# A change to a kernel

A Trainium2 kernel in raw Bass. Each change is traced through the code before it is run; then its result is given, and at the end why.

## The inputs

The reference program's inputs, by name, type and shape:

~~~text
x: float32 [6250, 128]
src: int32 [106250]
dst: int32 [106250]
edge_weight: float32 [106250]
L0_gnn_W1: float32 [257, 128]
L0_gnn_b1: float32 [128]
L0_gnn_W2: float32 [128, 128]
L0_gnn_b2: float32 [128]
L0_gnn_U1: float32 [256, 128]
L0_gnn_c1: float32 [128]
L0_gnn_U2: float32 [128, 128]
L0_gnn_c2: float32 [128]
L1_gnn_factors: float32 [6250, 128]
L1_gnn_Wm: float32 [256, 128]
L1_gnn_bm: float32 [128]
L1_gnn_Wc: float32 [256, 128]
L1_gnn_bc: float32 [128]
L2_gnn_W: float32 [4, 128, 32]
L2_gnn_a_l: float32 [4, 32]
L2_gnn_a_r: float32 [4, 32]
L3_gnn_W_in: float32 [2, 128, 128]
L3_gnn_W_out: float32 [2, 128, 128]
~~~

## The kernel

This version passes the check below. Parts that the changes do not touch are left out, as marked.

~~~python
from contextlib import ExitStack
import concourse.bass as bass
from concourse import mybir
P = 128
E = 106250
N = 6250
F = 128
HEADS = 4
HID = F // HEADS
EB = 512
CT = EB // P
NB = -(-E // EB)
NB += -NB % CT
EP = NB * EB
# ... lines 15 to 20 stand in the diff
NR = -(-N // P)
CLEARED = (0, 16, 32)
GROUP_TILES = [min(CT, NR - g * CT) for g in range(NG)]
SLOTS = 4
RING = 8
STRETCH = 8
START_TURN = 8
DEEP = 4
assert NB % (2 * STRETCH) == 0 and STRETCH * CT * 4 == P
BIG = 3.0e38
# ... lines 31 to 35 left out
I32 = mybir.dt.int32
U8 = mybir.dt.uint8
# ... lines 38 to 60 left out
def gnn_program(nc, a, out):
# ... lines 62 to 66 left out
    def sem(name):
        return ctx.enter_context(nc.semaphore(name))
    def dram(name, shape, dt=F32):
        return nc.dram_tensor(name, shape, dt, kind="Internal").ap()
    with ctx:
        meta_d = dram("edge_meta", [3, EP], BF16)
        rank_d = dram("edge_rank", [1, EP], U8)
        weight_d = dram("edge_weight_padded", [1, EP])
        dst_d = dram("dst_rows", [T, P])
        last_first_d = dram("tile_last_first", [1, T], BF16)
# ... lines 77 to 88 left out
        ident = sb("ident", [P, P])
        x_nm = sb("x_nm", [P, NT, F])
        xT = sb("xT", [P, NP])
        src_cols = sb("src_cols", [P, T], I32)
        rank_cols = sb("rank_cols", [P, T])
        need_i = [sb(f"need_i{j}", [1, NG], I32) for j in range(3)]
        first_dst = sb("first_dst", [P, TC], I32)
# ... lines 96 to 107 left out
        gath_all = sb("gath", [P, 2 * STRETCH, CT, F + HEADS])
        gath = [gath_all[:, s, :, :] for s in range(2 * STRETCH)]
# ... lines 110 to 141 left out
        bank = [ps(f"bank{k}") for k in range(8)]
# ... lines 143 to 145 left out
        v_done = sem("v_done")
# ... lines 147 to 198 left out
        def part(q, s, unroll, n):
            lo = q * (unroll * n) + s * n
            return slice(lo, lo + n) if isinstance(q, int) else bass.ds(lo, n)
        with ExitStack() as pctx:
            def psb(name, shape, dt=F32):
                return pctx.enter_context(nc.sbuf_tensor(name, shape, dt))
            used = {"gath": 0, "x": 0}
            def carve(where, shape, dt=F32):
                n = shape[0] * (shape[1] if len(shape) > 1 else 1)
                words = n // {BF16: 2, U8: 4}.get(dt, 1)
                flat = gath_all[:, :, :, :].rearrange("p s c f -> p (s c f)") if where == "gath" else x_nm[:, :, :].rearrange("p t f -> p (t f)")
                t = flat[:, used[where]:used[where] + words]
# ... lines 211 to 228 stand in the diff
            node_i = psb("node_i", [P, NT], I32)
            node_f = psb("node_f", [P, NT])
            tail = psb("tail", [1, P])
            tiles = psb("tiles", [P, NT])
            tiles_i = psb("tiles_i", [P, NT], I32)
            inside = psb("inside", [P, NT])
            start_f = psb("start_f", [P, NT])
            end_f = psb("end_f", [P, NT])
            lone = psb("lone", [P, NT])
            need_f = psb("need_f", [1, NG])
            start_t = psb("start_t", [NT, P])
            end_t = psb("end_t", [NT, P])
            found = xT[:, :].rearrange("p (t k) -> p t k", k=P)
# ... lines 242 to 249 stand in the diff
            found_in = [sem(f"prep_found_in{g}") for g in range(4)]; start_ready = psem("prep_start_ready"); start_out = psem("prep_start_out")
            start_written = psem("prep_start_written"); end_in = sem("prep_end_in"); back_ready = psem("prep_back_ready")
            weights_in = psem("weights_in"); heads_ready = psem("prep_heads_ready"); dst_ready = psem("prep_dst_ready"); scores_ready = psem("prep_scores_ready")
            wm_in = psem("wm_in"); fac_in = [psem(f"fac_in{s}") for s in range(SLOTS)]
            fac_last = same[0]; fac_last_ready = psem("fac_last_ready")
# ... lines 255 to 284 stand in the diff
                                   (w2[:, :], a["L0_gnn_W2"]), (b2[:, :], a["L0_gnn_b2"].partition_broadcast(P)),
                                   (u1[:, :, :], a["L0_gnn_U1"].rearrange("(t p) n -> p t n", p=P)),
                                   (c1[:, :], a["L0_gnn_c1"].rearrange("(p o) -> p o", o=1)),
# ... lines 288 to 293 left out
                                   (ar[:, :], a["L2_gnn_a_r"].rearrange("k h -> (k h)").partition_broadcast(P)),
                                   (w_in[:, :, :], a["L3_gnn_W_in"].rearrange("t p n -> p t n")),
                                   (w_out[:, :, :], a["L3_gnn_W_out"].rearrange("t p n -> p t n"))):
# ... lines 297 to 314 stand in the diff
                    sp.dma_start(x_nm[:, 0:whole, :], a["x"][0:whole * P, :].rearrange("(t p) f -> p t f", p=P)).then_inc(n_load, 16)
                    sp.dma_start(x_nm[0:N - whole * P, whole, :], a["x"][whole * P:N, :]).then_inc(n_load, 16)
                    for free, n in ((n_agg_free, 2), (n_rows_free, 2), (n_x_bank_free, 1), (n_bank_free[7], 1), (n_bank_free[5], 1), (n_bank_free[3], 1),
# ... lines 318 to 326 left out
                    sp.sem_inc(start_written, -32)
                    sp.dma_start(end_t[:, :], start_d[0, 1:NP + 1].rearrange("(t p) -> t p", p=P)).then_inc(end_in, 16)
                    sp.wait_ge(scores_ready, 1)
# ... lines 330 to 335 stand in the diff
                def _(act):
                    act.wait_ge(zero_ready, 1)
                    act.sem_inc(zero_ready, -1)
                    act.sem_inc(fac_bank_free, 1)
# ... lines 340 to 352 stand in the diff
                            act.sem_inc(fac_last_ready, -1)
                            act.dma_start(fac_last[0:N % EB, 0, :], fac[N - N % EB:N, :]).then_inc(fac_in[s], 16)
                        else:
                            act.dma_start(recv[s][:, :, :], fac[part(q, s, SLOTS, EB), :].rearrange("(t p) f -> p t f", p=P)).then_inc(fac_in[s], 16)
                    def keep_turned(q, s):
                        act.wait_ge(fac_turned, 1)
                        act.sem_inc(fac_turned, -1)
                        act.activation(hid[s % 2][:, :], bank[5 + s % 2][:, :], ACT.Copy).then_inc(facT, 1)
                    def store(q, s):
                        if not (isinstance(q, int) and q == 0 and s < 2):
# ... lines 363 to 366 left out
                        act.activation(rows[s % 2][:, :, 0:F], bank[7][:, :].rearrange("p (t f) -> p t f", f=F), ACT.Copy).then_inc(a_done, 1)
                        act.wait_ge(a_done, 1)
                        act.sem_inc(a_done, -1)
# ... lines 370 to 377 stand in the diff
                    act.wait_ge(fac_bank_free, 1)
# ... lines 379 to 388 stand in the diff
                    pool.memset(tail[:, :], float(EP)).then_inc(p_done, 1)
                    pool.iota(node_i[:, :], pattern=[[P, NT]], base=0, channel_multiplier=1).then_inc(p_done, 1)
                    pool.iota(count_i[:, :], pattern=[[1, P]], base=0, channel_multiplier=0).then_inc(p_done, 1)
                    pool.memset(below_all[:, :], 1.0).then_inc(p_done, 1)
                    pool.wait_ge(p_done, 9)
                    pool.sem_inc(p_done, -9)
                    pool.sem_inc(filled, 1)
                    pool.affine_select(out=ident[:, :], in_=ident[:, :], compare_op=ALU.not_equal, fill=1.0, base=0,
                                       pattern=[[-1, P]], channel_multiplier=1).then_inc(ident_done, 1)
                    pool.affine_select(out=over_head[:, :], in_=over_head[:, :], compare_op=ALU.not_equal, fill=1.0, base=0,
# ... lines 399 to 406 stand in the diff
                        for t in range(quarter[g], quarter[g + 1]):
                            pool.indirect_dma_start(out=found[:, t, :], out_offset=None, in_=dst_d[:, :],
                                                    in_offset=bass.IndirectOffsetOnAxis(ap=tiles_i[:, t:t + 1], axis=0)).then_inc(found_in[g], 16)
                @block.vector
                def _(v):
                    def chain(ins):
                        ins.then_inc(v_done, 1)
                        v.wait_ge(v_done, 1)
                        v.sem_inc(v_done, -1)
                    chain(v.memset(zeros[:, :], 0.0))
                    v.sem_inc(zero_ready, 1)
                    chain(v.memset(fac_last[:, :, :], 0.0))
                    v.sem_inc(fac_last_ready, 1)
                    chain(v.memset(x_nm[:, N // P:NT, :], 0.0))
                    for s in range(2):
                        chain(v.memset(scan[s][:, :], 0.0))
                    chain(v.memset(zero_c[:, :], 0.0))
                    chain(v.memset(low_c[:, :], -BIG))
# ... lines 425 to 448 stand in the diff
                    v.sem_inc(hot_made, 1)
                    v.wait_ge(turned, 1)
                    v.sem_inc(turned, -1)
                    chain(v.tensor_copy(count_f[0:NT, 0:1], bank[3][0:NT, P:P + 1]))
                    chain(v.scalar_tensor_tensor(upto[0:NT, :], upto[0:NT, :], count_f[0:NT, 0:1], bank[3][0:NT, 0:P], ALU.add, ALU.subtract))
                    v.sem_inc(hot_made, 1)
                    v.wait_ge(turned, 1)
                    v.sem_inc(turned, -1)
# ... lines 457 to 487 stand in the diff
                    chain(v.reduce_sum(head_of[:, :], ones_at.rearrange("p t h -> p h t"), mybir.AxisListType.X))
                    v.sem_inc(heads_ready, 1)
                    v.wait_ge(turned, 1)
                    v.sem_inc(turned, -1)
                    chain(v.tensor_copy(head_ofT[:, :], bank[4][0:HEADS, 0:P]))
                    v.wait_ge(weights_in, 16 * 18)
                    for m, w in enumerate((al, ar)):
                        by_head = w[:, :].rearrange("p (h d) -> p h d", h=HEADS)
                        chain(v.tensor_tensor(by_head, by_head, wh[:, :, :], ALU.mult))
                        chain(v.reduce_sum(w_score[:, m, :], by_head, mybir.AxisListType.X))
                    v.sem_inc(scores_ready, 1)
                    def count_inside(lo, hi, g):
                        v.wait_ge(found_in[g], 16 * (hi - lo))
                        v.sem_inc(v_done, 1)
                        with v.Fori(lo // 2, hi // 2) as q:
# ... lines 503 to 518 left out
                    v.wait_ge(turned, 1)
                    v.sem_inc(turned, -1)
                    chain(v.tensor_copy(start_t[:, :], bank[2][0:NT, 0:P]))
                    v.sem_inc(start_out, 1)
                    v.wait_ge(turned, 1)
                    v.sem_inc(turned, -1)
# ... lines 525 to 529 left out
                    chain(v.tensor_tensor(inv_deg[:, :], inv_deg[:, :], mask[:, :], ALU.mult))
                    chain(v.tensor_scalar(end_f[:, :], end_f[:, :], -1.0, 0.0, ALU.add, ALU.max))
                    chain(v.tensor_copy(end_i[:, :], end_f[:, :]))
                    chain(v.tensor_scalar(node_f[:, :], node_f[:, :], float(EP), None, ALU.add))
                    chain(v.tensor_tensor(lone[:, :], start_f[:, :], node_f[:, :], ALU.subtract))
                    chain(v.tensor_tensor(lone[:, :], lone[:, :], mask[:, :], ALU.mult))
                    chain(v.tensor_tensor(lone[:, :], lone[:, :], node_f[:, :], ALU.add))
                    chain(v.tensor_copy(start_i[:, :], lone[:, :]))
                    for at in (start_i, end_i):
                        v.tensor_scalar(node_i[:, :], at[:, :], P - 1, 2, ALU.bitwise_and, ALU.logical_shift_left).then_inc(v_done, 1)
                        v.tensor_scalar(tiles_i[:, :], at[:, :], 7, CT - 1, ALU.logical_shift_right, ALU.bitwise_and).then_inc(v_done, 1)
# ... lines 541 to 543 left out
                        chain(v.tensor_scalar(at[:, :], at[:, :], -EB, None, ALU.bitwise_and))
                        chain(v.tensor_tensor(at[:, :], at[:, :], node_i[:, :], ALU.bitwise_or))
                @block.tensor
                def _(pe):
# ... lines 548 to 555 stand in the diff
                    pe.matmul(bank[3][0:NT, P:P + 1], below_all[:, :], upto[0:NT, P - 1:P], start=True, stop=True).then_inc(turned, 1)
                    pe.wait_ge(hot_made, 1)
                    pe.sem_inc(hot_made, -1)
# ... lines 559 to 570 stand in the diff
                    pe.wait_ge(wm_in, 16)
                    pe.sem_inc(wm_in, -16)
                    def turn(q, s):
                        pe.wait_ge(fac_in[s], 16)
                        pe.sem_inc(fac_in[s], -16)
                        t = fac_last if isinstance(q, int) and q * SLOTS + s == NG - 1 else recv[s]
                        for c in range(CT):
                            ins = pe.transpose(bank[5 + s % 2][:, c * P:(c + 1) * P], t[:, c, :], ident[:, :])
                        ins.then_inc(fac_turned, 1)
                    def product(q, s):
# ... lines 581 to 584 left out
                        for c in range(CT):
                            ins = pe.matmul(bank[7][:, c * P:(c + 1) * P], hid[s % 2][:, c * P:(c + 1) * P], wm[:, 1, :], start=True, stop=True)
                        ins.then_inc(fac_tab, 1)
                    for i in range(NG + 1):
# ... lines 589 to 592 left out
                        if i == START_TURN:
                            pe.wait_ge(start_ready, 1)
                            pe.sem_inc(start_ready, -1)
                            pe.transpose(bank[2][0:NT, 0:P], start_f[:, :], ident[:, :]).then_inc(turned, 1)
                        if i == START_TURN + 1:
                            pe.wait_ge(end_in, 16)
                            pe.sem_inc(end_in, -16)
                            pe.transpose(bank[3][:, 0:NT], end_t[:, :], ident[0:NT, 0:NT]).then_inc(turned, 1)
                    pe.wait_ge(turn_free, 2)
                    pe.sem_inc(turn_free, -2)
# ... lines 603 to 623 left out
        def node_phase(k):
# ... lines 625 to 648 left out
            def tiles(q, s):
                lo = (2 * q + s) * CT
# ... lines 651 to 653 left out
            def gpsimd(pool):
# ... lines 655 to 681 left out
                if makes_recv:
                    pool.wait_ge(n_recv_all, 1)
                    pool.sem_inc(n_recv_all, -1)
                    for c in range(TC):
                        pool.indirect_dma_start(out=first_scores[:, c, :] if k == 2 else firsts[c // CT][:, c % CT, :], out_offset=None, in_=(score_d if k == 2 else recv_d)[:, :],
                                                in_offset=bass.IndirectOffsetOnAxis(ap=first_dst[:, c:c + 1], axis=0)).then_inc(firsts_got, 16)
# ... lines 688 to 690 left out
            def sync(sp):
# ... lines 692 to 702 left out
                def store_out(q, s):
# ... lines 704 to 709 left out
                    if whole < CT and N % P:
                        sp.dma_start(out[N - N % P:N, :], x_nm[0:N % P, N // P, :]).then_inc(out_done, 16)
                work = [(0, store_table)] * (to_d is not None) + [(0, store_receivers)] * makes_recv + [(0, store_out)] * (k == 5)
                if k == 1:
                    for h in range(HEADS):
                        for t, m in ((bar_c, 1), (first_c, 2)):
                            sp.dma_start(t[h::HEADS, :, :], meta_d[m, :].rearrange("(b t e) -> t b e", t=RT, e=P)).then_inc(t_marks, 16)
                    sp.dma_start(last_bar[:, :], last_first_d[0, :].partition_broadcast(HEADS)).then_inc(t_marks, 16)
                    per = T * HEADS // P
                    sp.dma_start(first_score_d[0:EP, :].rearrange("(p r) f -> p (r f)", p=P).rearrange("p (r f) -> p r f", f=P),
                                 low_c[:, :].unsqueeze(1).to_broadcast([P, per, P])).then_inc(cleared, 16)
                if k == 2:
                    flat = att_scan_d[EP - CLEARED[2] * EB:EP, :].rearrange("(p r) f -> p (r f)", p=P)
                    sp.dma_start(flat.rearrange("p (r f) -> p r f", f=P), zero_c[:, :].unsqueeze(1).to_broadcast([P, CLEARED[2] * CT * (F + HEADS) // P, P])).then_inc(cleared, 16)
                if work:
                    straight(NG, 2, *work)
                if k == 0:
                    sp.dma_start(scan_d[EP - CLEARED[1] * EB:EP, :].rearrange("(p r) f -> p r f", p=P),
                                 zero_c[:, :].unsqueeze(1).to_broadcast([P, CLEARED[1] * CT, F])).then_inc(cleared, 16)
# ... lines 729 to 731 left out
                if k == 5:
                    sp.wait_ge(out_done, 16 * (NG + (N % EB > P)))
            def vector(v):
                def chain(ins, n=1):
                    ins.then_inc(v_done, 1)
                    v.wait_ge(v_done, n)
                    v.sem_inc(v_done, -n)
# ... lines 739 to 803 left out
                def normalize(q, s):
# ... lines 805 to 809 left out
                    for c in range(w):
                        v.tensor_scalar(x[:, c, :], y[:, c, :], mv[s][:, c, 0:1], rstd[:, c:c + 1], ALU.subtract, ALU.mult).then_inc(v_done, 1)
# ... lines 812 to 849 left out
                if k in (3, 4):
                    for s in range(2):
                        left = (NG + 1 - s) // 2 if k == 3 else 1
                        v.wait_ge(n_stored[s], 16 * left)
                        v.sem_inc(n_stored[s], -16 * left)
# ... lines 855 to 860 left out
                def chain(ins):
                    ins.then_inc(a_done, 1)
                    act.wait_ge(a_done, 1)
                    act.sem_inc(a_done, -1)
# ... lines 865 to 964 left out
        def edge_phase(k):
# ... lines 966 to 972 left out
            def gpsimd(pool):
                def gather(q, s):
# ... lines 975 to 979 left out
                    for c in range(CT):
                        t = (q * RING + s) * CT + c
                        pool.indirect_dma_start(out=landed[s][:, c, 0:width], out_offset=None, in_=table[:, :],
                                                in_offset=bass.IndirectOffsetOnAxis(ap=src_cols[:, t:t + 1], axis=0)).then_inc(gathered[s], 16)
# ... lines 984 to 988 left out
            def sync(sp):
# ... lines 990 to 999 left out
                def load(q, s):
                    sp.wait_ge(e_meta_free, 1)
                    sp.sem_inc(e_meta_free, -1)
                    if s % 2 == 0:
                        sp.wait_ge(e_rank_free, 1)
                        sp.sem_inc(e_rank_free, -1)
                        sp.dma_start(rank_pair[s // 2][:, :], rank_d[0, part(q, s // 2, SLOTS // 2, 2 * EB)].partition_broadcast(P)).then_inc(rank_in[s // 2], 16)
                    sp.dma_start(meta[s][:, :], meta_d[1, part(q, s, SLOTS, EB)].partition_broadcast(P)).then_inc(meta_in[s], 16)
# ... lines 1008 to 1053 left out
            def scalar(act):
                def chain(ins):
                    ins.then_inc(a_done, 1)
                    act.wait_ge(a_done, 1)
                    act.sem_inc(a_done, -1)
# ... lines 1059 to 1083 left out
                def load(q, s):
# ... lines 1085 to 1087 left out
                    act.dma_start(meta[r][:, :], meta_d[0, part(q, s, RING, EB)].partition_broadcast(P)).then_inc(meta_in[r], 16)
# ... lines 1089 to 1098 left out
                def chain(ins):
                    ins.then_inc(v_done, 1)
                    v.wait_ge(v_done, 1)
                    v.sem_inc(v_done, -1)
# ... lines 1103 to 1132 left out
        def mean_phase(k):
# ... lines 1134 to 1137 left out
            def gpsimd(pool):
                for i in range(NB):
# ... lines 1140 to 1142 left out
                    for c in range(CT):
                        t = i * CT + c
                        pool.indirect_dma_start(out=gath[s][:, c, 0:F], out_offset=None, in_=table[:, :],
                                                in_offset=bass.IndirectOffsetOnAxis(ap=src_cols[:, t:t + 1], axis=0)).then_inc(gathered[s], 16)
            def sync(sp):
                def load_marks(j):
                    if j >= 2:
                        sp.wait_ge(e_scan, base + (j - 1) * RING)
                    sp.dma_start(marks[j % 2], meta_d[0, j * RING * EB:(j + 1) * RING * EB].partition_broadcast(P)).then_inc(meta_in[j % 2], 16)
# ... lines 1152 to 1195 left out
            def vector(v):
                for i in range(NB):
# ... lines 1198 to 1206 left out
                    v.tensor_tensor_scan(sums[i % DEEP][:, :], go_on, pre_ps[i % DEEP][:, :], sums[(i - 1) % DEEP][:, EB - 1:EB], ALU.mult, ALU.add).then_inc(e_scan, 1)
# ... lines 1208 to 1210 left out
        def relation_phase():
# ... lines 1212 to 1220 left out
            def sync(sp):
# ... lines 1222 to 1230 left out
                def load(q, s):
                    sp.wait_ge(e_recv_free, 1)
                    sp.sem_inc(e_recv_free, -1)
                    if s % 2 == 0:
                        sp.wait_ge(e_rank_free, 1)
                        sp.sem_inc(e_rank_free, -1)
                        sp.dma_start(rank_pair[s // 2][:, :], rank_d[0, part(q, s // 2, SLOTS // 2, 2 * EB)].partition_broadcast(P)).then_inc(rank_in[s // 2], 16)
                    sp.dma_start(meta[s][0:1, :], meta_d[0:1, part(q, s, SLOTS, EB)]).then_inc(recv_in[s], 16)
# ... lines 1239 to 1275 left out
                def chain(ins):
                    ins.then_inc(a_done, 1)
                    act.wait_ge(a_done, 1)
                    act.sem_inc(a_done, -1)
# ... lines 1280 to 1305 left out
            def vector(v):
# ... lines 1307 to 1310 left out
                def chain(ins):
                    ins.then_inc(v_done, 1)
                    v.wait_ge(v_done, 1)
                    v.sem_inc(v_done, -1)
                def same_receiver(q, s):
# ... lines 1316 to 1320 left out
                    v.tensor_tensor(same_ring[s][:, :, :], rank[s][:, :].rearrange("p (c e) -> p c e", e=P),
                                    rank_cols[:, part(q, s, SLOTS, CT)].unsqueeze(2).to_broadcast([P, CT, P]), ALU.is_equal).then_inc(e_same, 1)
# ... lines 1323 to 1337 left out
        def attention_phase():
            U, SB = 2 * STRETCH, STRETCH
# ... lines 1340 to 1342 left out
            def gpsimd(pool):
                def gather(q, s):
                    pool.wait_ge(t_gath_free, 1)
                    pool.sem_inc(t_gath_free, -1)
                    for c in range(CT):
                        t = (q * U + s) * CT + c
                        pool.indirect_dma_start(out=gath[s][:, c, :], out_offset=None, in_=att_d[:, :],
                                                in_offset=bass.IndirectOffsetOnAxis(ap=src_cols[:, t:t + 1], axis=0)).then_inc(t_gathered[s], 16)
# ... lines 1351 to 1367 left out
            def tensor(pe):
                pe.wait_ge(over_made, 1)
                pe.sem_inc(over_made, -1)
                def turn_receivers(q, s):
# ... lines 1372 to 1376 left out
                    pe.transpose(hold_ps[:, 0:P], score_in[b][:, :, :].rearrange("p b f -> p (b f)"), ident[:, :]).then_inc(t_er, 1)
                def stretch(q, s):
# ... lines 1379 to 1385 left out
                    pe.transpose(cb[:, 0:P], send_c[:, :], ident[:, :]).then_inc(t_scoreT, 1)
# ... lines 1387 to 1403 left out
                    pe.transpose(cb[:, 0:P], sum_c[:, :], ident[:, :]).then_inc(t_sumT, 1)
# ... lines 1405 to 1421 left out
            def scalar(act):
                def chain(ins):
                    ins.then_inc(a_done, 1)
                    act.wait_ge(a_done, 1)
                    act.sem_inc(a_done, -1)
# ... lines 1427 to 1456 left out
                def keep_rows(q, s):
# ... lines 1458 to 1464 left out
                    lo = (s % SB) * CT * HEADS
# ... lines 1466 to 1474 left out
            def vector(v):
# ... lines 1476 to 1478 left out
                def chain(ins):
                    ins.then_inc(v_done, 1)
                    v.wait_ge(v_done, 1)
                    v.sem_inc(v_done, -1)
                v.wait_ge(t_marks, 16 * (2 * HEADS + 1))
                v.sem_inc(t_marks, -(16 * (2 * HEADS + 1)))
                def hold(q, s):
                    if s % SB != 4:
                        return
                    bar = bar_c[:, part(q, s // SB, 2, 1), :].rearrange("p o e -> p (o e)")
# ... lines 1489 to 1492 left out
                def stretch(q, s):
# ... lines 1494 to 1496 left out
                    bar, first = bar_c[:, part(q, b, 2, 1), :].rearrange("p o e -> p (o e)"), first_c[:, part(q, b, 2, 1), :].rearrange("p o e -> p (o e)")
# ... lines 1498 to 1551 left out
                def weigh(q, s):
                    lo = (s % SB) * CT * HEADS
# ... lines 1554 to 1566 left out
        def run(*programs):
            with nc.Block() as block:
                @block.gpsimd
                def _(pool):
# ... lines 1571 to 1573 left out
                def _(sp):
# ... lines 1575 to 1577 left out
                def _(pe):
# ... lines 1579 to 1581 left out
                def _(act):
# ... lines 1583 to 1585 left out
                def _(v):
# ... lines 1587 to 1619 left out
~~~

## The check

Each version is built for the chip and then run in the instruction-level simulator with its race detector on. The run must end, and the outputs must be finite and agree with the reference within bounds. A version can fail by a data race, a semaphore race, a deadlock, NaN or inf, wrong values, a read of memory that it has not written, or a refusal by the build. The simulator fills memory that was never written with NaN and refuses most reads of bytes that still belong to an earlier tile.

## Change 1, to the kernel above

~~~diff
--- before.py
+++ after.py
@@ -15,6 +15,9 @@
 T = EP // P
 TC = -(-T // P)
 TL = T - (TC - 1) * P
+TQ = 8
+PP = T // TQ
+assert T % TQ == 0 and 96 < PP <= P
 NG = -(-N // EB)
 NT = NG * CT
 NP = NT * P
@@ -211,18 +214,19 @@
                 used[where] += words
                 t = t if dt == F32 else t.bitcast(dt)
                 return t.rearrange("p (a b) -> p a b", b=shape[1]) if len(shape) > 1 else t
-            dst_r, src_r = carve("x", [TC, P], I32), carve("x", [TC, P], I32)
-            prev_r = psb("prev_r", [P, TC], I32)
-            prev_f = psb("prev_f", [P, TC])
-            goes, bar, first_b = (carve("x", [TC, P], BF16) for _ in range(3))
-            rank_b = carve("x", [TC, P], U8)
-            begins = carve("x", [TC, P])
-            dst_f, src_f, rank_f = carve("gath", [TC, P]), carve("gath", [TC, P]), carve("gath", [TC, P])
+            dst_r, src_r = carve("x", [TQ, P], I32), carve("x", [TQ, P], I32)
+            prev_r = psb("prev_r", [P, 1], I32)
+            prev_f = psb("prev_f", [P, 1])
+            lasts_b = psb("lasts_b", [P, TQ], BF16)
+            goes, bar, first_b = (carve("x", [TQ, P], BF16) for _ in range(3))
+            rank_b = carve("x", [TQ, P], U8)
+            begins = carve("x", [TQ, P])
+            dst_f, src_f, rank_f = carve("gath", [TQ, P]), carve("gath", [TQ, P]), carve("gath", [TQ, P])
             zeros = carve("gath", [EP * F // P // (2 * NG)])
-            of_last = carve("gath", [TC * (NT + P) // 2])
+            of_last = carve("gath", [TQ * (NT + P) // 2])
             of_last = of_last.bitcast(BF16)
-            high_hot, low_hot = (t.rearrange("p (c b) -> p c b", c=TC) for t in (of_last[:, 0:TC * NT], of_last[:, TC * NT:TC * (NT + P)]))
-            split_i, split_f = (carve("gath", [2, TC], t) for t in (I32, F32))
+            high_hot, low_hot = (t.rearrange("p (c b) -> p c b", c=TQ) for t in (of_last[:, 0:TQ * NT], of_last[:, TQ * NT:TQ * (NT + P)]))
+            split_i, split_f = (carve("gath", [2, TQ], t) for t in (I32, F32))
             upto = carve("gath", [P])
             junk = (carve("gath", [P]), small[:, 0, :])
             count_i, count_f, below_all = psb("count_i", [P, P], I32), psb("count_f", [P, P]), psb("below_all", [NT, NT])
@@ -242,8 +246,8 @@
             quarter = (0, 12, 26, 40, NT)
             def psem(name):
                 return pctx.enter_context(nc.semaphore(name))
-            filled = psem("prep_filled"); zeroed = psem("prep_zeroed"); zero_ready = psem("prep_zero_ready")
-            loaded = psem("prep_loaded"); ident_done = sem("ident_done")
+            filled = psem("prep_filled"); zeroed = [psem(f"prep_zeroed{b}") for b in range(2)]; zero_ready = psem("prep_zero_ready")
+            loaded = psem("prep_loaded"); firsts_in = psem("prep_firsts_in"); ident_done = sem("ident_done")
             marked = psem("prep_marked"); written = psem("prep_written"); turned = psem("prep_turned")
             rows_f_ready = psem("prep_rows_f_ready"); p_done = psem("p_done"); turn_free = psem("prep_turn_free")
             dst_written = psem("prep_dst_written"); hot_made = psem("prep_hot_made"); tiles_ready = psem("prep_tiles_ready")
@@ -255,30 +259,30 @@
             fac_turned = psem("fac_turned"); fac_tab = psem("fac_tab")
             facT = psem("facT"); fac_bank_free = psem("fac_bank_free")
             fac_stored = [psem(f"fac_stored{s}") for s in range(2)]
-            full = (TC - 1) * P
-            rest = E // P - full
-            left = E % P
+            run = TQ * P
+            left = E - (PP - 1) * run
+            def flat(t):
+                return t.rearrange("p c k -> p (c k)")
             with nc.Block() as block:
                 @block.sync
                 def _(sp):
                     sp.wait_ge(filled, 3)
                     sp.sem_inc(filled, -3)
                     for r, t in ((dst_r, a["dst"]), (src_r, a["src"])):
-                        sp.dma_start(r[:, 0:TC - 1, :], t[0:full * P].rearrange("(c p k) -> p c k", p=P, k=P)).then_inc(loaded, 16)
-                        sp.dma_start(r[0:rest, TC - 1, :], t[full * P:(full + rest) * P].rearrange("(p k) -> p k", k=P)).then_inc(loaded, 16)
-                        sp.dma_start(r[rest:rest + 1, TC - 1, 0:left], t[E - left:E].rearrange("(p k) -> p k", p=1)).then_inc(loaded, 16)
+                        sp.dma_start(flat(r)[0:PP - 1, :], t[0:E - left].rearrange("(p k) -> p k", k=run)).then_inc(loaded, 16)
+                        sp.dma_start(flat(r)[PP - 1:PP, 0:left], t[E - left:E].rearrange("(p k) -> p k", p=1)).then_inc(loaded, 16)
                     with nc.allow_non_contiguous_dma("one word of each tile"):
+                        sp.dma_start(prev_r[1:PP, :], a["dst"][0:E - left].rearrange("(p k) -> p k", k=run)[:, run - 1:run]).then_inc(loaded, 16)
                         for c in range(TC):
-                            lo, n = (1, P - 1) if c == 0 else (0, P if c < TC - 1 else rest + 1)
-                            first = (c * P + lo - 1) * P
-                            sp.dma_start(prev_r[lo:lo + n, c:c + 1],
-                                         a["dst"][first:first + n * P].rearrange("(p k) -> p k", k=P)[:, P - 1:P]).then_inc(loaded, 16)
+                            n = P if c < TC - 1 else E // P - c * P
+                            sp.dma_start(first_dst[0:n, c:c + 1], a["dst"][c * P * P:(c * P + n) * P].rearrange("(p k) -> p k", k=P)[:, 0:1]).then_inc(firsts_in, 16)
+                        if E % P:
+                            n = E // P - (TC - 1) * P
+                            sp.dma_start(first_dst[n:n + 1, TC - 1:TC], a["dst"][E - E % P:E - E % P + 1].rearrange("(p k) -> p k", p=1)).then_inc(firsts_in, 16)
                     sp.dma_start(wm[:, :, :], a["L1_gnn_Wm"].rearrange("(t p) n -> p t n", p=P)).then_inc(wm_in, 16)
                     sp.wait_ge(dst_ready, 1)
                     sp.sem_inc(dst_ready, -1)
-                    for c in range(TC):
-                        n = P if c < TC - 1 else TL
-                        sp.dma_start(dst_d[c * P:c * P + n, :], dst_f[0:n, c, :]).then_inc(dst_written, 16)
+                    sp.dma_start(dst_d.rearrange("(p c) k -> p (c k)", c=TQ), flat(dst_f)[0:PP, :]).then_inc(dst_written, 16)
                     for t, src in ((w1[:, 0, :], a["L0_gnn_W1"][0:F, :]), (w1[:, 1, :], a["L0_gnn_W1"][F:2 * F, :]),
                                    (w1w[:, :], a["L0_gnn_W1"][2 * F:2 * F + 1, :]),
                                    (b1[:, :], a["L0_gnn_b1"].rearrange("(p o) -> p o", o=1)),
@@ -297,18 +301,14 @@
                         sp.dma_start(t, src).then_inc(weights_in, 16)
                     sp.wait_ge(marked, 1)
                     sp.sem_inc(marked, -1)
-                    for c in range(TC):
-                        n = P if c < TC - 1 else TL
-                        at = slice(c * P * P, (c * P + n) * P)
-                        for m, r in enumerate((goes, bar, first_b)):
-                            sp.dma_start(meta_d[m, at].rearrange("(p k) -> p k", k=P), r[0:n, c, :]).then_inc(written, 16)
-                        sp.dma_start(rank_d[0, at].rearrange("(p k) -> p k", k=P), rank_b[0:n, c, :]).then_inc(written, 16)
-                        with nc.allow_non_contiguous_dma("one word of each tile"):
-                            sp.dma_start(last_first_d[0, c * P:c * P + n].rearrange("(p o) -> p o", o=1), first_b[0:n, c, P - 1:P]).then_inc(written, 16)
+                    for m, r in enumerate((goes, bar, first_b)):
+                        sp.dma_start(meta_d[m, :].rearrange("(p k) -> p k", k=run), flat(r)[0:PP, :]).then_inc(written, 16)
+                    sp.dma_start(rank_d[0, :].rearrange("(p k) -> p k", k=run), flat(rank_b)[0:PP, :]).then_inc(written, 16)
+                    sp.dma_start(last_first_d[0, :].rearrange("(p c) -> p c", c=TQ), lasts_b[0:PP, :]).then_inc(written, 16)
                     sp.dma_start(weight_d[0:1, E:EP], zeros[0:1, 0:EP - E]).then_inc(written, 16)
                     sp.dma_start(weight_d[0, 0:E].rearrange("(p k) -> p k", k=1250), a["edge_weight"].rearrange("(p k) -> p k", k=1250)).then_inc(written, 16)
-                    sp.wait_ge(written, 16 * (5 * TC + 2))
-                    sp.sem_inc(written, -(16 * (5 * TC + 2)))
+                    sp.wait_ge(written, 16 * 7)
+                    sp.sem_inc(written, -16 * 7)
                     sp.wait_ge(n_load_ready, 1)
                     sp.sem_inc(n_load_ready, -1)
                     whole = N // P
@@ -330,6 +330,8 @@
                     sp.sem_inc(scores_ready, -1)
                     sp.wait_ge(weights_in, 16 * 18)
                     sp.sem_inc(weights_in, -16 * 18)
+                    sp.wait_ge(firsts_in, 16 * (TC + (E % P > 0)))
+                    sp.sem_inc(firsts_in, -16 * (TC + (E % P > 0)))
                     sp.wait_ge(n_load, 32)
                     sp.sem_inc(n_load, -32)
                 @block.scalar
@@ -340,13 +342,13 @@
                     fac = a["L1_gnn_factors"]
                     z = first_d[0:EP, :].rearrange("(p k r) f -> p k (r f)", p=P, k=2 * NG)
                     def fill(q, s):
-                        if not (isinstance(q, int) and q == 0 and s == 0):
-                            act.wait_ge(zeroed, 32)
-                            act.sem_inc(zeroed, -32)
+                        if not (isinstance(q, int) and q == 0 and s < 2):
+                            act.wait_ge(zeroed[s % 2], 32)
+                            act.sem_inc(zeroed[s % 2], -32)
                         for j in range(2):
                             lo = q * (2 * SLOTS) + (2 * s + j)
                             z_at = z[:, lo:lo + 1, :] if isinstance(q, int) else z[:, bass.ds(lo, 1), :]
-                            act.dma_start(z_at, zeros.unsqueeze(1)).then_inc(zeroed, 16)
+                            act.dma_start(z_at, zeros.unsqueeze(1)).then_inc(zeroed[s % 2], 16)
                     def load(q, s):
                         if isinstance(q, int) and q * SLOTS + s == NG - 1:
                             act.wait_ge(fac_last_ready, 1)
@@ -370,8 +372,9 @@
                         act.sem_inc(fac_bank_free, 1)
                         act.dma_start(factor_d[part(q, s, SLOTS, EB), :].rearrange("(t p) f -> p t f", p=P), rows[s % 2][:, :, 0:F]).then_inc(fac_stored[s % 2], 16)
                     steps(act, NG, SLOTS, (0, load), (0, fill), (3, keep_turned), (4, store))
-                    act.wait_ge(zeroed, 32)
-                    act.sem_inc(zeroed, -32)
+                    for b in range(2):
+                        act.wait_ge(zeroed[b], 32)
+                        act.sem_inc(zeroed[b], -32)
                     for s in range(2):
                         act.wait_ge(fac_stored[s], 16)
                         act.sem_inc(fac_stored[s], -16)
@@ -379,10 +382,12 @@
                     act.sem_inc(fac_bank_free, -1)
                 @block.gpsimd
                 def _(pool):
-                    pool.memset(dst_r[:, TC - 1, :], N).then_inc(filled, 1)
-                    pool.memset(src_r[:, TC - 1, :], 0).then_inc(filled, 1)
-                    pool.memset(prev_r[:, 1:TC], N).then_inc(p_done, 1)
-                    pool.memset(prev_r[:, 0:1], -1).then_inc(p_done, 1)
+                    pool.memset(flat(dst_r)[96:P, :], N).then_inc(filled, 1)
+                    pool.wait_ge(filled, 1)
+                    pool.memset(flat(src_r)[96:P, :], 0).then_inc(filled, 1)
+                    pool.wait_ge(filled, 2)
+                    pool.memset(first_dst[:, :], N).then_inc(p_done, 1)
+                    pool.memset(prev_r[:, :], -1).then_inc(p_done, 1)
                     pool.memset(ident[:, :], 0.0).then_inc(p_done, 1)
                     pool.memset(eps[:, :], LN_EPS).then_inc(p_done, 1)
                     pool.memset(over_head[:, :], 0.0).then_inc(p_done, 1)
@@ -399,8 +404,8 @@
                                        pattern=[[-1, RT * HEADS], [0, HID]], channel_multiplier=1).then_inc(ident_done, 1)
                     pool.affine_select(out=below_all[:, :], in_=below_all[:, :], compare_op=ALU.is_gt, fill=0.0, base=0,
                                        pattern=[[1, NT]], channel_multiplier=-1).then_inc(ident_done, 1)
-                    pool.wait_ge(dst_written, 16 * TC)
-                    pool.sem_inc(dst_written, -16 * TC)
+                    pool.wait_ge(dst_written, 16)
+                    pool.sem_inc(dst_written, -16)
                     pool.wait_ge(tiles_ready, 1)
                     pool.sem_inc(tiles_ready, -1)
                     for g in range(4):
@@ -425,24 +430,23 @@
                     chain(v.memset(ones_row[:, :], 1.0))
                     chain(v.memset(max_carry[:, :], 0.0))
                     chain(v.memset(sum_carry[:, :], 0.0))
-                    v.wait_ge(loaded, 16 * (6 + TC))
-                    v.sem_inc(loaded, -16 * (6 + TC))
-                    v.tensor_copy(dst_f[:, :, :], dst_r[:, :, :]).then_inc(v_done, 1)
-                    v.tensor_copy(prev_f[:, :], prev_r[:, :]).then_inc(v_done, 1)
-                    v.tensor_copy(first_dst[:, :], dst_r[:, :, 0]).then_inc(v_done, 1)
+                    v.wait_ge(loaded, 16 * 5)
+                    v.sem_inc(loaded, -16 * 5)
+                    v.tensor_copy(flat(dst_f)[0:PP, :], flat(dst_r)[0:PP, :]).then_inc(v_done, 1)
+                    v.tensor_copy(prev_f[0:PP, :], prev_r[0:PP, :]).then_inc(v_done, 1)
                     v.tensor_copy(node_f[:, :], node_i[:, :]).then_inc(v_done, 1)
-                    v.wait_ge(v_done, 4)
-                    v.sem_inc(v_done, -4)
-                    v.sem_inc(dst_ready, 1)
-                    last_i = dst_r[:, :, P - 1]
-                    v.tensor_copy(count_f[:, :], count_i[:, :]).then_inc(v_done, 1)
-                    v.tensor_scalar(split_i[:, 0, :], last_i, P.bit_length() - 1, None, ALU.logical_shift_right).then_inc(v_done, 1)
-                    v.tensor_scalar(split_i[:, 1, :], last_i, P - 1, None, ALU.bitwise_and).then_inc(v_done, 1)
                     v.wait_ge(v_done, 3)
                     v.sem_inc(v_done, -3)
-                    chain(v.tensor_copy(split_f[:, :, :], split_i[:, :, :]))
-                    v.tensor_tensor(high_hot[:, :, :], split_f[:, 0, :].unsqueeze(2).to_broadcast([P, TC, NT]), count_f[:, 0:NT].unsqueeze(1).to_broadcast([P, TC, NT]), ALU.is_equal).then_inc(hot_made, 1)
-                    v.tensor_tensor(low_hot[:, :, :], split_f[:, 1, :].unsqueeze(2).to_broadcast([P, TC, P]), count_f[:, :].unsqueeze(1).to_broadcast([P, TC, P]), ALU.is_equal).then_inc(hot_made, 1)
+                    v.sem_inc(dst_ready, 1)
+                    last_i = dst_r[0:PP, :, P - 1]
+                    v.tensor_copy(count_f[:, :], count_i[:, :]).then_inc(v_done, 1)
+                    v.tensor_scalar(split_i[0:PP, 0, :], last_i, P.bit_length() - 1, None, ALU.logical_shift_right).then_inc(v_done, 1)
+                    v.tensor_scalar(split_i[0:PP, 1, :], last_i, P - 1, None, ALU.bitwise_and).then_inc(v_done, 1)
+                    v.wait_ge(v_done, 3)
+                    v.sem_inc(v_done, -3)
+                    chain(v.tensor_copy(split_f[0:PP, :, :], split_i[0:PP, :, :]))
+                    v.tensor_tensor(high_hot[0:PP, :, :], split_f[0:PP, 0, :].unsqueeze(2).to_broadcast([PP, TQ, NT]), count_f[0:PP, 0:NT].unsqueeze(1).to_broadcast([PP, TQ, NT]), ALU.is_equal).then_inc(hot_made, 1)
+                    v.tensor_tensor(low_hot[0:PP, :, :], split_f[0:PP, 1, :].unsqueeze(2).to_broadcast([PP, TQ, P]), count_f[0:PP, :].unsqueeze(1).to_broadcast([PP, TQ, P]), ALU.is_equal).then_inc(hot_made, 1)
                     v.wait_ge(turned, 1)
                     v.sem_inc(turned, -1)
                     chain(v.tensor_tensor_scan(upto[0:NT, :], zero_c[0:NT, :], bank[3][0:NT, 0:P], 0.0, ALU.add, ALU.add))
@@ -457,31 +461,32 @@
                     chain(v.tensor_scalar(tiles[:, :], bank[3][:, 2 * P:2 * P + NT], float(T - 1), None, ALU.min))
                     chain(v.tensor_copy(tiles_i[:, :], tiles[:, :]))
                     v.sem_inc(tiles_ready, 1)
-                    v.tensor_tensor(goes[:, :, 1:P], dst_f[:, :, 1:P], dst_f[:, :, 0:P - 1], ALU.is_equal).then_inc(v_done, 1)
-                    v.tensor_tensor(goes[:, :, 0], dst_f[:, :, 0], prev_f[:, :], ALU.is_equal).then_inc(v_done, 1)
+                    v.tensor_tensor(flat(goes)[0:PP, 1:run], flat(dst_f)[0:PP, 1:run], flat(dst_f)[0:PP, 0:run - 1], ALU.is_equal).then_inc(v_done, 1)
+                    v.tensor_tensor(flat(goes)[0:PP, 0:1], flat(dst_f)[0:PP, 0:1], prev_f[0:PP, :], ALU.is_equal).then_inc(v_done, 1)
                     v.wait_ge(v_done, 2)
                     v.sem_inc(v_done, -2)
-                    chain(v.tensor_scalar(bar[:, :, :], goes[:, :, :], -1.0, BIG, ALU.add, ALU.mult))
-                    chain(v.tensor_scalar(begins[:, :, :], goes[:, :, :], -1.0, 1.0, ALU.mult, ALU.add))
-                    chain(v.memset(begins[:, :, 0:1], 0.0))
-                    for c in range(TC):
-                        v.tensor_tensor_scan(rank_f[:, c, :], begins[:, c, :], begins[:, c, :], 0.0, ALU.add, ALU.max).then_inc(v_done, 1)
-                    v.wait_ge(v_done, TC)
-                    v.sem_inc(v_done, -TC)
-                    chain(v.tensor_copy(rank_b[:, :, :], rank_f[:, :, :]))
-                    chain(v.tensor_scalar(begins[:, :, :], rank_f[:, :, :], 0.0, None, ALU.is_equal))
-                    chain(v.tensor_tensor(begins[:, :, :], begins[:, :, :], goes[:, :, 0:1].to_broadcast([P, TC, P]), ALU.mult))
-                    chain(v.tensor_scalar(first_b[:, :, :], begins[:, :, :], -1.0, BIG, ALU.add, ALU.mult))
+                    chain(v.tensor_scalar(flat(bar)[0:PP, :], flat(goes)[0:PP, :], -1.0, BIG, ALU.add, ALU.mult))
+                    chain(v.tensor_scalar(flat(begins)[0:PP, :], flat(goes)[0:PP, :], -1.0, 1.0, ALU.mult, ALU.add))
+                    chain(v.memset(begins[0:PP, :, 0:1], 0.0))
+                    for c in range(TQ):
+                        v.tensor_tensor_scan(rank_f[0:PP, c, :], begins[0:PP, c, :], begins[0:PP, c, :], 0.0, ALU.add, ALU.max).then_inc(v_done, 1)
+                    v.wait_ge(v_done, TQ)
+                    v.sem_inc(v_done, -TQ)
+                    chain(v.tensor_copy(flat(rank_b)[0:PP, :], flat(rank_f)[0:PP, :]))
+                    chain(v.tensor_scalar(flat(begins)[0:PP, :], flat(rank_f)[0:PP, :], 0.0, None, ALU.is_equal))
+                    chain(v.tensor_tensor(begins[0:PP, :, :], begins[0:PP, :, :], goes[0:PP, :, 0:1].to_broadcast([PP, TQ, P]), ALU.mult))
+                    chain(v.tensor_scalar(flat(first_b)[0:PP, :], flat(begins)[0:PP, :], -1.0, BIG, ALU.add, ALU.mult))
+                    chain(v.tensor_copy(lasts_b[0:PP, :], first_b[0:PP, :, P - 1]))
                     v.sem_inc(marked, 1)
-                    chain(v.tensor_copy(src_f[:, :, :], src_r[:, :, :]))
+                    chain(v.tensor_copy(flat(src_f)[0:PP, :], flat(src_r)[0:PP, :]))
                     v.sem_inc(rows_f_ready, 1)
                     v.sem_inc(n_load_ready, 1)
-                    for c in range(TC):
-                        n = P if c < TC - 1 else TL
+                    src_at, rank_at = (t[:, :].rearrange("p (q c) -> p q c", c=TQ) for t in (src_cols, rank_cols))
+                    for c in range(TQ):
                         v.wait_ge(turned, 1)
                         v.sem_inc(turned, -1)
-                        v.tensor_copy(src_cols[:, c * P:c * P + n], bank[c % 2][:, 0:n])
-                        v.tensor_copy(rank_cols[:, c * P:c * P + n], bank[c % 2][:, P:P + n]).then_inc(turn_free, 1)
+                        v.tensor_copy(src_at[:, :, c], bank[c % 2][:, 0:PP])
+                        v.tensor_copy(rank_at[:, :, c], bank[c % 2][:, P:P + PP]).then_inc(turn_free, 1)
                     v.wait_ge(ident_done, 3)
                     ones_at = over_head[:, :].rearrange("p (t h d) -> p t h d", h=HEADS, d=HID)[:, :, :, 0]
                     chain(v.reduce_sum(tile_of[:, :], ones_at, mybir.AxisListType.X))
@@ -548,8 +553,8 @@
                     pe.wait_ge(ident_done, 3)
                     pe.wait_ge(hot_made, 2)
                     pe.sem_inc(hot_made, -2)
-                    for c in range(TC):
-                        ins = pe.matmul(bank[3][0:NT, 0:P], high_hot[:, c, :], low_hot[:, c, :], start=c == 0, stop=c == TC - 1)
+                    for c in range(TQ):
+                        ins = pe.matmul(bank[3][0:NT, 0:P], high_hot[0:PP, c, :], low_hot[0:PP, c, :], start=c == 0, stop=c == TQ - 1)
                     ins.then_inc(turned, 1)
                     pe.wait_ge(hot_made, 1)
                     pe.sem_inc(hot_made, -1)
@@ -559,12 +564,12 @@
                     pe.transpose(bank[3][:, 2 * P:2 * P + NT], upto[0:NT, :], ident[0:NT, 0:NT]).then_inc(turned, 1)
                     pe.wait_ge(rows_f_ready, 1)
                     pe.sem_inc(rows_f_ready, -1)
-                    for c in range(TC):
+                    for c in range(TQ):
                         if c >= 2:
                             pe.wait_ge(turn_free, 1)
                             pe.sem_inc(turn_free, -1)
-                        pe.transpose(bank[c % 2][:, 0:P], src_f[:, c, :], ident[:, :])
-                        pe.transpose(bank[c % 2][:, P:2 * P], rank_f[:, c, :], ident[:, :]).then_inc(turned, 1)
+                        pe.transpose(bank[c % 2][:, 0:PP], src_f[0:PP, c, :], ident[0:PP, 0:PP])
+                        pe.transpose(bank[c % 2][:, P:P + PP], rank_f[0:PP, c, :], ident[0:PP, 0:PP]).then_inc(turned, 1)
                     pe.wait_ge(heads_ready, 1)
                     pe.sem_inc(heads_ready, -1)
                     pe.transpose(bank[4][0:HEADS, 0:P], head_of[:, :], ident[:, :]).then_inc(turned, 1)
~~~

### Trace

1. Hunks in order.
- Constants: adds `TQ = 8`, `PP = T // TQ` and an assert.
- Carves: staging buffers go from [TC, P] to [TQ, P]; `prev_r` and `prev_f` become [P, 1]; `lasts_b` is new.
- Semaphores: `zeroed` becomes two; `firsts_in` is new.
- Sync engine: `run`, `left` and `flat` are set; loads of `dst_r`, `src_r`, `prev_r` and `first_dst` change, as does the store to `dst_d`.
- Sync engine, marks: stores become whole-row, and `written` falls to 7 DMAs.
- Sync engine, end: a wait on `firsts_in`.
- Scalar engine: `fill` uses `zeroed[s % 2]`, with two final waits.
- Pool: new memsets of `dst_r`, `src_r` and `first_dst`; `dst_written` falls to 16.
- Vector: partitions 0:PP, flat marks, strided `src_at` and `rank_at`.
- Tensor engine: K = PP, TQ trips, banks 0, 1 and 3.

2. Constants. 106250/512 rounds up to 208 blocks, so EP = 106496, T = 832, TC = 7 and TL = 64. Then PP = 104, 832 % 8 = 0 and 96 < 104 <= 128, so the assert holds. NG = 13, NT = 52, `run` = 1024, and `left` = 106250 - 103*1024 = 778. Partition p, column c now holds tile 8p + c.

3. Do the carves fit, and does anything else write them? In "x", the words are 1024 + 1024 + 3*512 + 256 + 1024 = 4864 of 6656. The vector memset `x_nm[:, N // P:NT, :]` begins at word 48*128 = 6144, so it does not touch them. In "gath", 3072 + 106496/26 = 4096 gives 7168, `of_last` adds 8*180/2 = 720, the splits add 32, and `upto` and `junk` add 256. The total is 8176 of 16*4*132 = 8448 words. `high_hot` takes 416 and `low_hot` 1024 of the 1440 bf16 elements. Both fit.

4. Is every byte of `dst_r` and `src_r` in rows 0..103 written before it is read? DMA fills rows 0..102 and row 103 columns 0..777; columns 778..1023 of row 103 come from `pool.memset(flat(dst_r)[96:P, :], N)`. Start 96 with 32 partitions covers one quadrant. Rows 96..103 are written twice, so order matters: `sp.wait_ge(filled, 3)` needs both memset completions and the `pool.sem_inc(filled, 1)` that follows `p_done` 9. The added Pool waits at 1 and 2 precede that third increment in Pool's program, so the subtraction of 3 cannot starve them.

5. `p_done`: `first_dst`, `prev_r`, `ident`, `eps`, `over_head`, `tail`, two iotas and `below_all` make nine. The -1 in `prev_r` and the N in `first_dst` are therefore complete before any DMA writes those tiles.

6. `loaded`: two DMAs for each of two inputs plus one for `prev_r` make 5, matching `v.wait_ge(loaded, 16 * 5)`. `prev_r[1:PP, :]` takes element 1023 of rows 0..102, which is dst[1024p - 1] for p = 1..103. Row 0 keeps -1.

7. `first_dst`, formerly a vector copy. For c = 0..5, n = 128; for c = 6, n = 830 - 768 = 62, with source slice 98304..106240, exactly 62 tiles. The tenfold remainder (E % P = 10) adds `first_dst[62:63, 6:7]` from dst[106240]. Row 63 of column 6 and the rows beyond stay N, as padding requires. That is 8 DMAs, and `16 * (TC + (E % P > 0))` is 128. The destinations are disjoint words. The printed readers, the `firsts_got` gathers, are in node phases after this block, and the sync program waits for the full count first. An early reader does not appear in the printed lines.

8. `dst_d`: "(p c) k -> p (c k)" gives [104, 1024], so row 8p + c receives `dst_f[p, c, :]`. One DMA raises `dst_written` to 16, and Pool waits for 16. `dst_f` completes first because `dst_ready` follows `v.wait_ge(v_done, 3)`, whose three increments are the three printed copies. The full increment means the data has landed, so the dependent gathers are ordered, as the Trainium skill's DMA page requires.

9. The histogram. `last_i` is [104, 8], and every split and hot operand, and the `count_f` operand of both compares, is cut to 0:104. The products use K = 104, M = 52 and N = 128 in one bank, with start at c = 0 and stop at c = 7. All 832 tiles are counted, in an order that does not affect the sum. Losing the former 64 padding rows could matter only at bin N = 6250, and so only for larger node numbers. There the new count reaches 832 and `float(T - 1)` clamps it to 831. That closes.

10. Marks. `flat(goes)[0:PP, 1:run]` compares neighbours within 1024 edges, across inner tile boundaries too; column 0 uses `prev_f`. At row 103, column 778, N differs from a real node and gives 0; later padding gives 1. These two writes cover disjoint columns, and `v_done` 2 is awaited before `bar`. The rank scan still restarts per tile: `begins[0:PP, :, 0:1]` is zeroed and eight scans run, with a wait for 8. No rank exceeds 127, so U8 holds it. The multiply with `goes[0:PP, :, 0:1]` uses each tile's own first mark.

11. `lasts_b[0:PP, :]` is chained before `marked`. Its DMA view "(p c) -> p c" places it at 8p + c. Both last dims are contiguous, so dropping the non-contiguous allowance is harmless. `meta_d[m, :]` and `rank_d[0, :]` split as 104 by 1024 exactly. The count is 3 + 1 + 1 + 2 = 7, and `-16 * 7` is -112.

12. Can the x load overwrite staging still in use? It follows the wait for `written` and `n_load_ready`, the latter raised after the `src_f` copy. The mark reads and the last `src_r` read precede it. Closed.

13. Transposes. src_f[0:104, c, :] with a 104 by 104 identity gives [128, 104]; ranks go to columns 128..231 of the same bank. The second transpose may clear written bits, but the PSUM page says data is kept, and nothing accumulates. Trip c = 2 reuses bank 0 after one `turn_free`, trip 7 after the sixth; 8 raised less 6 leaves the final 2. The vector's second copy carries the increment; the strict FIFO vector queue with its pipeline drain puts the first copy's read before that completion. `src_at[:, :, c]` writes columns c, 8 + c, ..., 824 + c, so all 832 are filled, correctly ordered. PSUM is read as fp32, and the outputs are 4-byte SBUF elements.

14. `fill`. Fill i uses parity i % 2, because SLOTS is even. Parity 0 has fills 0, 2, ..., 12, seven of them, with six waits inside; parity 1 has six, with five inside. The final loop takes 32 from each, leaving zero. Is q a Python integer for fill 1? The body of `steps` is left out. `store`, at offset 4, uses the same `s < 2` test for its first two, at steps 4 and 5, which requires those steps to be unrolled; step 1 comes earlier. Each wait at 32 covers only the two outstanding DMAs of its own parity, so partial completions of other fills cannot meet it. The last z index is 2*12 + 1 = 25 of 26.

15. Names. `run` is later rebound by `def run`, but after this block. `flat` inside `carve` and in the k == 2 phase is a local assignment. The semaphores grow by two; the total cannot be formed from the printed lines.

16. No fault survives. The riskiest new access is `first_dst`, moved from the vector engine to eight DMAs over a memset; `sp.wait_ge(filled, 3)` closes its start and the `firsts_in` wait its end. The strided `src_at` writes close on the 8p + c map. The forecast is that the check is met, with the unseen semaphore total and `steps` the remaining doubt.

Verdict before the run: it passes the check (chance of passing: 87 in 100).

### Result

The version passed the check. It also gave the right result on a Trainium2 chip.

## Why change 1 passed

A near version failed with a semaphore race:

~~~text
SemaphoreRace: Activation (I-151) waits for semaphore $210 prep_zeroed >= 32, which can be met by Activation (I-144) (incremented it to 16), Activation (I-145) (incremented it to 32) and also by Activation (I-147) (incremented it to 48), Activation (I-148) (incremented it to 64): on hardware the wait may pass after either.
~~~

From that version to this one:

~~~diff
--- before.py
+++ after.py
@@ -247,5 +247,5 @@
             def psem(name):
                 return pctx.enter_context(nc.semaphore(name))
-            filled = psem("prep_filled"); zeroed = psem("prep_zeroed"); zero_ready = psem("prep_zero_ready")
+            filled = psem("prep_filled"); zeroed = [psem(f"prep_zeroed{b}") for b in range(2)]; zero_ready = psem("prep_zero_ready")
             loaded = psem("prep_loaded"); firsts_in = psem("prep_firsts_in"); ident_done = sem("ident_done")
             marked = psem("prep_marked"); written = psem("prep_written"); turned = psem("prep_turned")
@@ -344,10 +344,10 @@
                     def fill(q, s):
                         if not (isinstance(q, int) and q == 0 and s < 2):
-                            act.wait_ge(zeroed, 32)
-                            act.sem_inc(zeroed, -32)
+                            act.wait_ge(zeroed[s % 2], 32)
+                            act.sem_inc(zeroed[s % 2], -32)
                         for j in range(2):
                             lo = q * (2 * SLOTS) + (2 * s + j)
                             z_at = z[:, lo:lo + 1, :] if isinstance(q, int) else z[:, bass.ds(lo, 1), :]
-                            act.dma_start(z_at, zeros.unsqueeze(1)).then_inc(zeroed, 16)
+                            act.dma_start(z_at, zeros.unsqueeze(1)).then_inc(zeroed[s % 2], 16)
                     def load(q, s):
                         if isinstance(q, int) and q * SLOTS + s == NG - 1:
@@ -373,6 +373,7 @@
                         act.dma_start(factor_d[part(q, s, SLOTS, EB), :].rearrange("(t p) f -> p t f", p=P), rows[s % 2][:, :, 0:F]).then_inc(fac_stored[s % 2], 16)
                     steps(act, NG, SLOTS, (0, load), (0, fill), (3, keep_turned), (4, store))
-                    act.wait_ge(zeroed, 64)
-                    act.sem_inc(zeroed, -64)
+                    for b in range(2):
+                        act.wait_ge(zeroed[b], 32)
+                        act.sem_inc(zeroed[b], -32)
                     for s in range(2):
                         act.wait_ge(fac_stored[s], 16)
~~~

The place most likely to break is `fill` on the scalar engine. The first kernel skipped its wait only for `s == 0`, so each `act.wait_ge(zeroed, 32)` found just two DMAs of 16 outstanding. The change skips it for `s < 2`, so two fills, four DMAs worth 64, run ahead.

The near version made that skip with one semaphore. Its message says the wait I-151 for 32 can be met by I-144 and I-145 or by I-147 and I-148, which carry the count to 48 and 64. The two pairs fit fills 0 and 1, so the wait is likely the one at fill 2.

The rule is in the message, and the Trainium skill's DMA page agrees: DMAs in flight on one semaphore can fill each other's count.

Here `zeroed[s % 2]` gives each parity its own semaphore. The wait before fill i sees only the two DMAs of fill i - 2, so all 32 must be theirs. Of 13 fills, seven are even and six odd; six and five waits inside, then one final 32 each, leave zero. What the near version does on a chip is not shown; this version was right on one.

The trace in hindsight. Step 14 decided it: "Each wait at 32 covers only the two outstanding DMAs of its own parity" is the property the near version lacked. Recounted: 13 fills, seven and six, and a last z index of 25.

Step 14 also relied on the left-out body of `steps`, inferring from the `s < 2` test in `store` that fill 1 sees an integer q. Step 15 could not form the semaphore total. The pass settles that the build accepts it and that the early steps work. Step 16 ranked `first_dst` riskiest, whereas the run of the near version points to `zeroed`; step 14 had closed that as well.

To carry over. When a change lets one more group of DMAs run ahead before its first wait, count the increments in flight on that semaphore, and check that each wait's value can be reached only by the group it means, for instance by one semaphore per in-flight slot.
